# A change to a kernel

A Trainium2 kernel in raw Bass. Each change is traced through the code before it is run; then its result is given, and at the end why.

## The inputs

From the reference program:

~~~python
kernel_name = 'mk_seq_postln_d1_jaxref_r4_38a46f'
~~~

The reference program's inputs, by name, type and shape:

~~~text
L0_attn_hidden_states: float32 [2, 2048, 256]
L0_attn_Wq: float32 [256, 1024]
L0_attn_Wk: float32 [256, 128]
L0_attn_Wv: float32 [256, 128]
L0_attn_Wo: float32 [512, 256]
L0_ffn_fast_b: float32 [16, 16]
L0_ffn_w_fc: float32 [1024, 256]
L0_ffn_w_proj: float32 [256, 1024]
L0_ffn_u: float32 [1024, 16]
L0_ffn_v: float32 [16, 256]
L0_ffn_gate: float32 []
~~~

## The kernel

This version passes the check below. Parts that the changes do not touch are left out, as marked.

~~~python
from contextlib import ExitStack
import numpy as np
import concourse.bass as bass
from concourse import mybir
F32 = mybir.dt.float32
F32R = mybir.dt.float32r
ALU = mybir.AluOpType
ACT = mybir.ActivationFunctionType
AX_X = mybir.AxisListType.X
P = 128
BATCH, SEQ, HID = 2, 2048, 256
HEADS, KVH, D = 8, 2, 64
ROT = D // 4
FFN, RANK = 1024, 16
EPS = 1e-5
CHUNK = 512
NCH = SEQ // CHUNK
PAIRS = HEADS // 2
UNITS = NCH * PAIRS
STEPS = SEQ // P
# ... lines 21 to 32 stand in the diff
AHEAD = 3
PRIME = 4
def done(n):
    return n + PRIME
def attention_steps(eng, emit):
    for k in range(HEAD):
        emit(0, k)
    with eng.Fori(0, NCH - 1) as c:
        for k in range(HEAD, HEAD + PAIRS * STEPS):
# ... lines 42 to 44 left out
def first(c, p):
    return isinstance(c, int) and c == 0 and p == 0
def exists(c, p, ahead):
    return not (isinstance(c, int) and c == NCH - 1 and p + ahead >= PAIRS)
def layer_kernel(nc, x, xT, wq, wk, wv, wo, fast_bT, w_fc, w_proj, uT, v_lr, gate, tables, ident_in, out):
    ctx = ExitStack()
    with ctx:
        def sb(name, shape, dt=F32):
            return ctx.enter_context(nc.sbuf_tensor(name, shape, dt))
        def ps(name, shape):
            return ctx.enter_context(nc.psum_tensor(name, shape, F32))
        def sem(name):
            return ctx.enter_context(nc.semaphore(name))
        wqg_sb = sb("wqg_sb", [P, HC, 2 * HEADS * D])
        wk_sb = sb("wk_sb", [P, HC, P])
        wv_sb = sb("wv_sb", [P, HC, P])
        wo_sb = sb("wo_sb", [P, PAIRS, HID])
        wfcT = sb("wfcT", [P, HC, FFN])
        wpT = sb("wpT", [P, JT, HID], F32R)
        wp_scale = sb("wp_scale", [P, HID])
        ident = sb("ident", [P, P])
        ones = sb("ones", [P, D])
        gate_sb = sb("gate_sb", [P, 1])
        xT_sb = sb("xT_sb", [P, HC, SEQ])
        kab = sb("kab", [P, 2, KVH, SEQ], F32R)
        ka = kab[:, 0, :, :]
        kb = kab[:, 1, :, :]
        v_sb = sb("v_sb", [P, STEPS, P])
        qa = sb("qa", [P, PAIRS, 2, CHUNK], F32R)
        qb = sb("qb", [P, PAIRS, 2, CHUNK], F32R)
        og = sb("og", [P, UNITS, CHUNK])
        tables_sb = sb("tables_sb", [P, 2, 2, CHUNK])
        raw_sb = sb("raw_sb", [P, 2, CHUNK])
        rot_sb = sb("rot_sb", [P, 2, CHUNK])
        high_sb = sb("high_sb", [P, 2, CHUNK], F32R)
# ... lines 80 to 86 stand in the diff
        o_sb, g_sb, e_sb = oge[:, 0, :], oge[:, 1, :], oge[:, 2, :]
        stats = sb("stats", [P, TILES, 6])
        mv = sb("mv", [P, TILES, 2])
        var_eps = sb("var_eps", [P, TILES])
        std = sb("std", [P, TILES])
        rstd = sb("rstd", [P, TILES])
        scales = sb("scales", [P, 3, JT + HC])
        probs_halves = probs[:, :, :].rearrange("p r (h n) -> p r h n", h=2)
        acc_halves = acc[:, :, :].rearrange("p r (h n) -> p r h n", h=2)
# ... lines 96 to 98 left out
        high = [high_sb[:, i, :] for i in range(2)] + [acc_halves[:, i, 0, :].bitcast(F32R) for i in range(2)]
        low = [low_sb[:, i, :] for i in range(2)] + [acc_halves[:, i, 1, :].bitcast(F32R) for i in range(2)]
# ... lines 101 to 105 left out
        w_high, w_low = [ka[:, i, :].rearrange("p (h n) -> p h n", h=HC) for i in range(2)]
# ... lines 107 to 111 left out
        sq_high = qa[:, :, :, :].rearrange("p a h n -> p (a h) n")
        sq_low = qb[:, :, :, :].rearrange("p a h n -> p (a h) n")
# ... lines 114 to 121 left out
        fbT_sb = maxp[0:RANK, 0, 0:RANK]
        sc = ps("sc", [P, 4, CHUNK])
        mx = ps("mx", [P, 2, CHUNK])
        ob = ps("ob", [P, CHUNK])
        misc = ps("misc", [P, CHUNK])
        wfc_loaded = sem("wfc_loaded")
        ffn_loaded = sem("ffn_loaded")
        weights_loaded = sem("weights_loaded")
        setup_pe = sem("setup_pe")
        setup_act = sem("setup_act")
        setup_dve = sem("setup_dve")
        ones_set = sem("ones_set")
        rot_cleared = sem("rot_cleared")
        xT_loaded = sem("xT_loaded")
        tables_loaded = [sem(f"tables_loaded{i}") for i in range(SLOTS)]
        rot_placed = [sem(f"rot_placed{i}") for i in range(SLOTS)]
        placed = [sem(f"placed{i}") for i in range(SLOTS)]
        m_placed = sem("m_placed")
        xres_loaded = sem("xres_loaded")
        y_stored = sem("y_stored")
        q_ready = sem("q_ready")
        v_ready = sem("v_ready")
        max_ready = sem("max_ready")
        mt_ready = sem("mt_ready")
# ... lines 146 to 157 left out
        PE_SEMS = [q_ready, v_ready, max_ready, mt_ready, scores_ready, pv_done, den_ready, gate_ready,
# ... lines 159 to 172 left out
        maxed = sem("maxed")
        max8_done = sem("max8_done")
        m_copied = sem("m_copied")
        sum_b = sem("sum_b")
# ... lines 177 to 186 left out
        DVE_SEMS = [maxed, max8_done, m_copied, sum_b, den_used, recip_done, ln_chain, res_done, sq_split, y2_summed,
                    y2_done, var_ready, x1_done, post_done, x1t_split]
        sum_a = sem("sum_a")
# ... lines 190 to 193 left out
        POOL_SEMS = [w_split, sum_a, og_step, squared, *rope_step, *low_done]
# ... lines 195 to 197 left out
        FRONT = [("q", 0, 0, "dve"), ("k", 0, 1, "dve"), ("k", 1, 2, "pool"), ("k", 2, 3, "pool"),
                 ("k", 3, 0, "pool"), ("q", 1, 1, "pool"), ("q", 2, 0, "pool")]
        PRO = len(FRONT)
        per_batch = [sum(f[2] == slot for f in FRONT) + (UNITS - AHEAD + slot) // 2 * (slot < 2) for slot in range(SLOTS)]
        def front(s):
            return FRONT[s][2], sum(f[2] == FRONT[s][2] for f in FRONT[:s])
        def behind(p, c):
            slot = (p + 1) % 2
            return slot, sum(f[2] == slot for f in FRONT) + c * (PAIRS // 2) + p // 2
        def uses(stage, b):
            return b * per_batch[stage[0]] + stage[1]
# ... lines 209 to 217 stand in the diff
            eng.wait_ge(tables_loaded[slot], 16 * (i + 1))
            eng.tensor_tensor(raw[slot], raw[slot], table[slot][:, 0, :], ALU.mult).then_inc(rope_step[slot], 1)
            eng.tensor_tensor(rot[slot], rot[slot], table[slot][:, 1, :], ALU.mult).then_inc(rope_step[slot], 1)
        def rope_add(eng, stage, b):
            slot, i = stage[0], uses(stage, b)
            eng.wait_ge(rope_step[slot], done(3 * i + 2))
            eng.tensor_tensor(raw[slot], raw[slot], rot[slot], ALU.add).then_inc(rope_step[slot], 1)
        def rope_low(eng, stage, b):
            slot, i = stage[0], uses(stage, b)
# ... lines 227 to 236 stand in the diff
                eng.wait_ge(den_ready, done(b * UNITS + c * PAIRS + p - 1))
                ops.tensor_tensor(total, probs[:, (k - 1) % RING, cols], part, ALU.add).then_inc(summed, 2)
            elif t > 1:
                eng.wait_ge(probs_ready, done(n + 1))
                eng.wait_ge(summed, done(n))
                ops.tensor_tensor(total, total, part, ALU.add).then_inc(summed, 1)
        FRONT_BANKS = [misc, ob]
        MAX_PAIRS = [mx[:, :, :], sc[:, 2:4, :]]
        ROTARY_ROWS = slice(0, P, 4)
        block = ctx.enter_context(nc.Block())
        @block.sync
        def _(sp):
            sp.sem_inc(m_placed, 16)
            sp.sem_inc(y_stored, 16)
            for slot in range(SLOTS):
                sp.sem_inc(placed[slot], 96)
            sp.dma_start(wfc_nat, w_fc.rearrange("(j p) c -> p j c", p=P)).then_inc(wfc_loaded, 16)
            for dst, src in (
                    (fbT_sb, fast_bT), (v_lr_sb, v_lr), (gate_sb[:, :], gate), (uT_sb, uT), (ident[:, :], ident_in),
                    (wp_nat, w_proj.rearrange("(h p) j -> p h j", p=P))):
                sp.dma_start(dst, src).then_inc(ffn_loaded, 16)
            sp.dma_start(xT_sb[:, :, :], xT_v[:, :, 0:SEQ]).then_inc(xT_loaded, 16)
            for dst, src in (
# ... lines 260 to 263 left out
                sp.dma_start(dst, src).then_inc(weights_loaded, 16)
            def load_tables(stage, b, chunk, rows=slice(None)):
                slot = stage[0]
                sp.wait_ge(low_done[slot], done(uses(stage, b)))
                sp.dma_start(table[slot][rows], tables[rows, bass.ds(chunk, 1), :, :].rearrange("p a b n -> p (a b) n"))\
                  .then_inc(tables_loaded[slot], 16)
            def swap_rows(stage, number, b):
                slot = stage[0]
                sp.wait_ge(q_copied, done(b * STAGES + number + 1))
                for to, frm in ((0, 4), (4, 0)):
                    sp.dma_start(rot[slot][to::8], raw[slot][frm::8]).then_inc(rot_placed[slot], 16)
            def place(stage, b, targets):
                slot = stage[0]
# ... lines 277 to 294 stand in the diff
                    unit = b * UNITS + c * PAIRS + p
                    if t == 2 and has_q(c, p):
                        load_tables(behind(p, c), b, c + (p + AHEAD) // PAIRS, ROTARY_ROWS)
                    if t == 6 and has_q(c, p):
                        swap_rows(behind(p, c), PRO + c * PAIRS + p, b)
                    if t == 14 and has_q(c, p):
                        place(behind(p, c), b, q_targets((p + AHEAD) % PAIRS))
                    if t == 13 and exists(c, p, 1):
                        place_max(b, c, p + 1)
                return emit
# ... lines 305 to 311 stand in the diff
                                ROTARY_ROWS if FRONT[s][2] < 2 else slice(None))
                def front_swap(s):
                    swap_rows(front(s), s, b)
                def front_place(s):
                    what, n = FRONT[s][0:2]
                    place(front(s), b, k_targets(n) if what == "k" else q_targets(n))
                front_swap(0)
                front_swap(1)
                front_tables(2)
# ... lines 321 to 337 left out
                attention_steps(sp, step(b))
                def load_residual(c):
                    n = b * NCH + c
                    if c == 0:
                        sp.wait_ge(og_step, done(2 * UNITS * (b + 1)))
                    sp.wait_ge(res_done, done(n * TILES))
                    sp.dma_start(xres, x_tiles[:, n, :, :]).then_inc(xres_loaded, 16)
                load_residual(0)
                with sp.If(b < BATCH - 1):
                    sp.wait_ge(gate_ready, done((b + 1) * UNITS))
                    sp.dma_start(xT_sb[:, :, :], xT_v[:, :, SEQ:2 * SEQ]).then_inc(xT_loaded, 16)
                    for slot in range(2):
                        sp.dma_start(table[slot][ROTARY_ROWS], tables[ROTARY_ROWS, 0, :, :])\
                          .then_inc(tables_loaded[slot], 16)
                load_residual(1)
                for c in range(NCH):
                    n = b * NCH + c
                    sp.wait_ge(post_done, done(n + 1))
                    sp.dma_start(out_tiles[:, n, :, :], yout).then_inc(y_stored, 16)
                    if c + 2 < NCH:
                        load_residual(c + 2)
            sp.wait_ge(y_stored, 16 * (BATCH * NCH + 1))
        @block.tensor
        def _(pe):
# ... lines 362 to 366 left out
            for j in range(JT):
                mm = nc.tensor.matmul(sc[:, j // 2, (j % 2) * HID:(j % 2 + 1) * HID],
                                      uT_sb[:, j * P:(j + 1) * P], bv_sb, start=True, stop=True)
            mm.then_inc(setup_pe, 1)
            pe.wait_ge(setup_dve, 1)
            banks = [mx[:, 0, :], mx[:, 1, :], ob[:, :], misc[:, :]]
            for h in range(HC):
                for j in range(JT):
                    tr = nc.tensor.transpose(banks[2 * h + j // 4][:, (j % 4) * P:(j % 4 + 1) * P],
                                             wfc_w[:, j, h * P:(h + 1) * P], ident[:, :])
            tr.then_inc(setup_pe, 1)
            pe.wait_ge(setup_dve, 2)
            for j in range(JT):
                for h in range(HC):
# ... lines 381 to 387 stand in the diff
            mm.then_inc(setup_pe, 1)
            pe.wait_ge(setup_act, 3)
            def project(w, col, chunk, semaphore, bank=misc):
                for h in range(HC):
                    mm = nc.tensor.matmul(bank[:, :], w[:, h, col:col + P],
                                          xT_sb[:, h, bass.ds(chunk * CHUNK, CHUNK)],
                                          start=(h == 0), stop=(h == HC - 1))
                mm.then_inc(semaphore, 1)
            def v_group(g, b):
                if g >= 2:
                    pe.wait_ge(v_copied, done(b * TILES + g - 1))
                for i in range(TILES):
                    tile = g * TILES + i
                    for h in range(HC):
# ... lines 402 to 417 stand in the diff
            def scores(b, c, k):
                p, t = k // STEPS, k % STEPS
                n = (b * UNITS + c * PAIRS) * STEPS + k
                keys, kv = slice(t * P, (t + 1) * P), p % PAIRS // 2
                if t == 0:
                    pe.wait_ge(m_placed, 16 * (b * UNITS + c * PAIRS + p + 2))
                pe.wait_ge(probs_ready, done(n - 1))
                for hd in range(2):
# ... lines 426 to 433 stand in the diff
                n = (b * UNITS + c * PAIRS) * STEPS + k
                kv = p % PAIRS // 2
                pe.wait_ge(probs_ready, done(n + 1))
                if t == 0:
                    pe.wait_ge(o_copied, done(b * UNITS + c * PAIRS + p))
                for hd in range(2):
                    mm = nc.tensor.matmul(ob[hd * D:(hd + 1) * D, :], v_sb[:, t, kv * D:(kv + 1) * D],
                                          probs[:, k % RING, hd * CHUNK:(hd + 1) * CHUNK],
                                          start=(t == 0), stop=(t == STEPS - 1))
                mm.then_inc(pv_done, 1)
            def denominators(b, c, p):
                unit = b * UNITS + c * PAIRS + p
                pe.wait_ge(sum_a, done((unit + 1) * STEPS))
                pe.wait_ge(sum_b, done((unit + 1) * STEPS))
                for hd in range(2):
                    mm = nc.tensor.matmul(misc[hd * D:(hd + 1) * D, :], ones[:, :],
                                          acc[:, p % 2, hd * CHUNK:(hd + 1) * CHUNK], start=True, stop=True)
                mm.then_inc(den_ready, 1)
            def step(b):
                def emit(c, k):
# ... lines 454 to 467 stand in the diff
                    if t == 1 and not first(c, p):
                        pe.wait_ge(gate_copied, done(unit))
                        denominators(b, c, p - 1)
                    if t == 5 and has_q(c, p):
                        if first(c, p):
                            pe.wait_ge(m_copied, done(unit + 1))
                        else:
                            pe.wait_ge(den_used, done(unit))
                        project(wqg_sb, (p + AHEAD) % PAIRS * P, c + (p + AHEAD) // PAIRS, q_ready)
                    if t == 11 and exists(c, p, 1):
                        if has_q(c, p):
                            pe.wait_ge(q_copied, done(b * STAGES + c * PAIRS + PRO + p + 1))
                        else:
                            pe.wait_ge(den_used, done(unit))
                        max_transpose(b, c, p + 1)
                    if t == 13:
                        if exists(c, p, 1):
                            pe.wait_ge(m_copied, done(unit + 2))
# ... lines 486 to 493 stand in the diff
                if c >= 2:
                    pe.wait_ge(x1t_split, done((n - 1) * HC))
                for h in range(HC):
                    for p in range(PAIRS):
                        mm = nc.tensor.matmul(sc[:, h, :], wo_sb[:, p, h * P:(h + 1) * P],
                                              og[:, c * PAIRS + p, :], start=(p == 0), stop=(p == PAIRS - 1))
                    mm.then_inc(attn_ready, 1)
            def output_transposes(n):
                pe.wait_ge(attn_copied, done((n + 1) * HC))
                pe.wait_ge(res_done, done(n * TILES))
                for i in range(TILES):
                    for h in range(HC):
                        tr = nc.tensor.transpose(sc[:, 2 + i // 2, (i % 2) * HID + h * P:(i % 2) * HID + (h + 1) * P],
# ... lines 507 to 509 left out
            def x1_transposes(n, x1, attention_copies):
                pe.wait_ge(x1_done, done((n + 1) * TILES))
                pe.wait_ge(attn_copied, done(attention_copies))
                for h in range(HC):
                    for i in range(TILES):
                        tr = nc.tensor.transpose(sc[:, h, i * P:(i + 1) * P], x1[:, i, h * P:(h + 1) * P], ident[:, :])
                    tr.then_inc(x1t_ready, 1)
            def ffn_up(n):
                for j in range(JT):
# ... lines 519 to 522 left out
                    for w, x1t in ((w_high, x1_high), (w_low, x1_high), (w_high, x1_low)):
                        for h in range(HC):
                            if j == 0 and w is w_high:
                                pe.wait_ge(x1t_copied if x1t is x1_high else x1t_split, done(n * HC + h + 1))
                            mm = nc.tensor.matmul(mx[:, j % 2, :], w[:, h, j * P:(j + 1) * P], x1t[:, h, :],
                                                  start=(w is w_high and x1t is x1_high and h == 0),
                                                  stop=(x1t is x1_low and h == HC - 1))
                    mm.then_inc(ffn1_ready, 1)
            def ffn_down(n, hidden_tiles):
                for j in hidden_tiles:
# ... lines 533 to 535 left out
                    for i in range(TILES):
                        bank = (ob if i < 2 else misc)[:, (i % 2) * HID:(i % 2 + 1) * HID]
                        for part in (sq_high, sq_low):
                            mm = nc.tensor.matmul(bank, part[:, j, i * P:(i + 1) * P], wpT[:, j, :],
                                                  start=(j == 0 and part is sq_high and i % 2 == 0),
                                                  stop=(j == JT - 1 and part is sq_low and i % 2 == 1))
                        if j == JT - 1 and i % 2:
                            mm.then_inc(ffn2_ready, 1)
            with pe.Fori(0, BATCH) as b:
                pe.wait_ge(xT_loaded, 16 * (b + 1))
                pe.wait_ge(y2_done, done(b * NCH * TILES))
                pe.wait_ge(weights_loaded, 16 * 4)
                def front_project(s):
                    what, n = FRONT[s][0:2]
                    if s >= 2:
                        pe.wait_ge(q_copied, done(b * STAGES + s - 1))
                    if what == "k":
                        project(wk_sb, 0, n, q_ready, FRONT_BANKS[s % 2])
# ... lines 554 to 565 stand in the diff
                        pe.wait_ge(placed[0], placed_before(front(0), b, 1))
                    pe.wait_ge(placed[FRONT[s][2]], placed_before(front(s), b, 1))
                    for i in range(TILES * n, TILES * (n + 1)):
                        front_pair(0, i)
                for s in range(PRO - 1):
                    front_project(s)
                v_group(0, b)
                v_group(1, b)
                front_maxima(0)
                v_group(2, b)
                front_maxima(1)
                v_group(3, b)
                front_project(PRO - 1)
                front_maxima(2)
                front_maxima(3)
                stage = front(5)
                pe.wait_ge(placed[stage[0]], placed_before(stage, b, 1))
                for i in range(2):
# ... lines 584 to 594 stand in the diff
                first_n = b * NCH
                output_projection(first_n, 0)
                output_transposes(first_n)
                output_projection(first_n + 1, 1)
                x1_transposes(first_n, x1s[0], (first_n + 2) * HC)
                pe.wait_ge(w_split, done(4 * (b + 1)))
                for c in range(NCH):
                    ffn_up(first_n + c)
                    if c + 1 < NCH:
                        output_transposes(first_n + c + 1)
                    if c + 2 < NCH:
                        if c + 2 == NCH - 1:
                            pe.wait_ge(og_step, done(2 * UNITS * (b + 1)))
# ... lines 608 to 613 left out
        def _(act):
# ... lines 615 to 619 left out
            for h in range(HC):
                for q, bank in enumerate(([mx[:, 0, :], mx[:, 1, :]], [ob[:, :], misc[:, :]])[h]):
                    last = nc.scalar.copy(wfcT[:, h, q * CHUNK:(q + 1) * CHUNK], bank)
            last.then_inc(setup_act, 1)
            act.wait_ge(setup_pe, 4)
            for q in range(4):
                nc.scalar.copy(wpT[:, 2 * q:2 * q + 2, :], sc[:, q, :].rearrange("p (a c) -> p a c", a=2))
# ... lines 627 to 636 left out
            def round_stage(stage, b):
# ... lines 638 to 642 left out
                nc.scalar.copy(high[slot], raw[slot]).then_inc(rounded[slot], 1)
            def copy_v(g, b):
                act.wait_ge(v_ready, done(b * TILES + g + 1))
                nc.scalar.copy(v_sb[:, g * TILES:(g + 1) * TILES, :],
                               sc[:, g % 2, :].rearrange("p (a c) -> p a c", a=TILES)).then_inc(v_copied, 1)
            def copy_o(b, c, p):
                unit = b * UNITS + c * PAIRS + p
                act.wait_ge(pv_done, done((unit + 1) * STEPS))
                act.wait_ge(og_step, done(2 * unit))
                nc.scalar.copy(o_sb, ob[:, :]).then_inc(o_copied, 1)
            def step(b):
                def emit(c, k):
                    p, t = k // STEPS, k % STEPS
                    unit = b * UNITS + c * PAIRS + p
                    n = (b * UNITS + c * PAIRS) * STEPS + k
                    act.wait_ge(scores_ready, done(n + 1))
                    act.wait_ge(pv_done, done(n + 1 - RING))
                    act.wait_ge(sum_a, done(n + 1 - RING))
                    act.wait_ge(sum_b, done(n + 1 - RING))
                    nc.scalar.activation(probs[:, k % RING, :].rearrange("p (h n) -> p h n", h=2),
                                         sc[:, 2 * (k % 2):2 * (k % 2) + 2, :], ACT.Exp,
                                         scale=float(D) ** -0.5).then_inc(probs_ready, 1)
# ... lines 665 to 668 left out
                    if t == 14:
                        act.wait_ge(gate_ready, done(unit + 1))
                        act.wait_ge(og_step, done(2 * unit))
# ... lines 672 to 676 left out
            def copy_attention(n):
                act.wait_ge(tr_ready, done(2 * n))
                for h in range(HC):
                    act.wait_ge(attn_ready, done(n * HC + h + 1))
                    nc.scalar.copy(attnT[:, h, :], sc[:, h, :]).then_inc(attn_copied, 1)
# ... lines 682 to 684 left out
            def copy_x1(n):
                act.wait_ge(ffn1_ready, done(n * JT))
                for h in range(HC):
                    act.wait_ge(x1t_ready, done(n * HC + h + 1))
                    nc.scalar.copy(x1_high[:, h, :], sc[:, h, :]).then_inc(x1t_copied, 1)
            def relu(n, j):
                act.wait_ge(sq_split, done(n * JT + j + 1 - len(relu_ring)))
                act.wait_ge(ffn1_ready, done(n * JT + j + 1))
                nc.scalar.activation(relu_ring[j % 4], mx[:, j % 2, :], ACT.Relu).then_inc(relu_done, 1)
# ... lines 694 to 698 left out
            with act.Fori(0, BATCH) as b:
# ... lines 700 to 722 left out
                for q in range(4):
                    h, cols = q // 2, slice(q % 2 * CHUNK, (q % 2 + 1) * CHUNK)
# ... lines 725 to 744 left out
        def _(pool):
            for s in POOL_SEMS:
                pool.sem_inc(s, PRIME)
            def gated(b, c, p):
                unit = b * UNITS + c * PAIRS + p
                pool.wait_ge(recip_done, done(PARTS * (unit + 1)))
                nc.gpsimd.tensor_tensor(e_sb, e_sb, g_sb, ALU.mult).then_inc(og_step, 1)
                pool.wait_ge(og_step, done(2 * unit + 1))
                pool.wait_ge(o_copied, done(unit + 1))
                nc.gpsimd.tensor_tensor(og[:, c * PAIRS + p, :], o_sb, e_sb, ALU.mult)\
                  .then_inc(og_step, 1)
# ... lines 756 to 762 stand in the diff
                        rope(nc.gpsimd, behind(p, c), b)
                    if t == 8 and has_q(c, p):
                        rope_add(nc.gpsimd, behind(p, c), b)
# ... lines 766 to 771 stand in the diff
                    if FRONT[s][3] == "pool":
                        rope(nc.gpsimd, front(s), b)
                        rope_add(nc.gpsimd, front(s), b)
                        rope_low(nc.gpsimd, front(s), b)
                attention_steps(pool, step(b))
                for q in range(4):
                    h, cols = q // 2, slice(q % 2 * CHUNK, (q % 2 + 1) * CHUNK)
                    pool.wait_ge(w_rounded, done(4 * b + q + 1))
                    nc.gpsimd.tensor_tensor(w_low[:, h, cols], wfcT[:, h, cols], w_high[:, h, cols].bitcast(F32),
                                            ALU.subtract).then_inc(w_split, 1)
                gated(b, NCH - 1, PAIRS - 1)
                with pool.Fori(0, NCH) as c:
                    n = b * NCH + c
                    for j in range(JT):
                        pool.wait_ge(relu_done, done(n * JT + j + 1))
                        square = relu_ring[j % 4]
                        nc.gpsimd.tensor_tensor(square, square, square, ALU.mult).then_inc(squared, 1)
        @block.vector
# ... lines 790 to 796 stand in the diff
            def link(ins):
                chain[0] += 1
                ins.then_inc(ln_chain, 1)
                dve.wait_ge(ln_chain, done(chain[0]))
            full, half, neg = scales[:, 0, :], scales[:, 1, :], scales[:, 2, :]
            def thresholds(cols, w, count):
                link(nc.vector.tensor_reduce(full[:, cols], w, AX_X, ALU.add, apply_absolute_value=True))
                link(nc.vector.tensor_scalar(full[:, cols], full[:, cols], 1.0 / count, 1e-5, ALU.mult, ALU.max))
                nc.vector.tensor_scalar(half[:, cols], full[:, cols], 0.5, None, ALU.mult)
                link(nc.vector.tensor_scalar(neg[:, cols], full[:, cols], -0.5, None, ALU.mult))
            def below(dst, w, q):
                return nc.vector.tensor_scalar(dst, w, neg[:, q:q + 1], None, ALU.is_lt)
            def above_less_below(dst, w, q):
                return nc.vector.scalar_tensor_tensor(out=dst, in0=w, scalar=half[:, q:q + 1], in1=dst,
                                                      op0=ALU.is_gt, op1=ALU.subtract)
            dve.wait_ge(wfc_loaded, 16)
            thresholds(slice(0, JT), wfc_nat, HID)
# ... lines 814 to 820 left out
            for j in range(JT):
                last = nc.vector.scalar_tensor_tensor(
                    out=wfc_w[:, j, :], in0=wfc_w[:, j, :], scalar=full[:, j:j + 1],
                    in1=sc[:, j // 2, (j % 2) * HID:(j % 2 + 1) * HID], op0=ALU.mult, op1=ALU.add)
            last.then_inc(setup_dve, 1)
            dve.wait_ge(ffn_loaded, 16 * 6)
            thresholds(slice(JT, JT + HC), wp_nat, FFN)
            for h in range(HC):
                last = below(wp_w[:, h, :], wp_nat[:, h, :], JT + h)
                nc.vector.tensor_scalar(wp_scale[:, h * P:(h + 1) * P], ident[:, :],
                                        full[:, JT + h:JT + h + 1], None, ALU.mult)
            link(last)
# ... lines 833 to 849 stand in the diff
            def copy_max(b, c, p):
                unit = b * UNITS + c * PAIRS + p
                dve.wait_ge(mt_ready, done(unit + 1))
                dve.wait_ge(m_placed, 16 * (unit + 1))
                nc.vector.tensor_scalar(mrow[:, :], misc[0:2 * TILES, 0:P], -1.0, None, ALU.mult)\
                  .then_inc(m_copied, 1)
            def fold_denominator(b, c, p):
                unit = b * UNITS + c * PAIRS + p
                dve.wait_ge(den_ready, done(unit + 1))
                dve.wait_ge(gate_copied, done(unit + 1))
                nc.vector.scalar_tensor_tensor(out=e_sb, in0=e_sb, scalar=1.0, in1=misc[:, :],
                                               op0=ALU.add, op1=ALU.mult).then_inc(den_used, 1)
            def reciprocal(b, c, p, q):
                unit, cols = b * UNITS + c * PAIRS + p, slice(q * CHUNK // PARTS, (q + 1) * CHUNK // PARTS)
                if q == 0:
                    dve.wait_ge(den_used, done(unit + 1))
                nc.vector.reciprocal(e_sb[:, cols], e_sb[:, cols]).then_inc(recip_done, 1)
            def step(b):
# ... lines 868 to 888 stand in the diff
            LN_LINKS = 2 * TILES + 2
            setup_links = chain[0]
            def variances(count, src):
                base = setup_links + count * LN_LINKS
                end = TILES - 1
                nc.vector.bn_stats(stats[:, 0, :], src[:, 0, :]).then_inc(ln_chain, 1)
                for i in range(end):
                    dve.wait_ge(ln_chain, done(base + 2 * i + 1))
                    nc.vector.bn_stats(stats[:, i + 1, :], src[:, i + 1, :]).then_inc(ln_chain, 1)
# ... lines 898 to 903 left out
            def normalise(count, src, dst, signal):
# ... lines 905 to 907 left out
                for i in range(TILES):
                    last = nc.vector.tensor_scalar(dst[:, i, :], src[:, i, :], mv[:, i, 0:1], rstd[:, i:i + 1],
                                                   ALU.subtract, ALU.mult)
                    if signal is not None:
                        last.then_inc(signal, 1)
                return last
            def first_norm(n, c, count):
                dve.wait_ge(xres_loaded, 16 * (n + 1))
                for i in range(TILES):
                    if i % 2 == 0:
                        dve.wait_ge(tr_ready, done(2 * n + i // 2 + 1))
                    nc.vector.tensor_tensor(y1[:, i, :], sc[:, 2 + i // 2, (i % 2) * HID:(i % 2 + 1) * HID],
# ... lines 920 to 938 left out
            def split_x1(n):
                dve.wait_ge(ffn1_ready, done(n * JT))
                for h in range(HC):
                    dve.wait_ge(x1t_copied, done(n * HC + h + 1))
                    nc.vector.tensor_tensor(x1_low[:, h, :], sc[:, h, :], x1_high[:, h, :].bitcast(F32),
                                            ALU.subtract).then_inc(x1t_split, 1)
            def split_square(n, j):
                dve.wait_ge(sq_rounded, done(n * JT + j + 1))
                nc.vector.tensor_tensor(sq_low[:, j, :], relu_ring[j % 4], sq_high[:, j, :].bitcast(F32),
                                        ALU.subtract).then_inc(sq_split, 1)
            with dve.Fori(0, BATCH) as b:
                nc.vector.memset(probs[:, 3, :], 0.0).then_inc(rot_cleared, 1)
# ... lines 951 to 960 stand in the diff
                        rope_add(nc.vector, front(s), b)
# ... lines 962 to 971 stand in the diff
                attention_steps(dve, step(b))
                fold_denominator(b, NCH - 1, PAIRS - 1)
                for q in range(PARTS):
                    reciprocal(b, NCH - 1, PAIRS - 1, q)
                count = 2 * NCH * b
                first_norm(b * NCH, 0, count)
                for c in range(NCH):
                    n = b * NCH + c
# ... lines 980 to 990 left out
def has_q(c, p):
    return not (isinstance(c, int) and c == NCH - 1 and p >= 1)
def raw_words(ap):
    return ap.bitcast(F32)
def head_order():
    half, rest = ROT // 2, list(range(ROT, D))
    order = []
    for i in range(half):
        order += [i] + rest[6 * i:6 * i + 3] + [half + i] + rest[6 * i + 3:6 * i + 6]
    return np.array(order)
def rotary_tables():
# ... lines 1002 to 1004 left out
    for base in (0, D):
        first_half, second_half = slice(base, base + D, 8), slice(base + 4, base + D, 8)
        cos[first_half] = cos[second_half] = np.cos(angle)
        sin[first_half], sin[second_half] = -np.sin(angle), np.sin(angle)
    return np.stack([t.reshape(P, NCH, CHUNK) for t in (cos, sin)], axis=2)
def kernel(**inputs):
# ... lines 1011 to 1015 left out
    columns = np.concatenate([h * D + order for h in range(HEADS)] + [np.arange(HEADS * D, 2 * HEADS * D)])
    arrays = {
        "x": x, "xT": x.T, "wq": a["L0_attn_Wq"][:, columns], "wk": a["L0_attn_Wk"][:, columns[:KVH * D]], "wv": a["L0_attn_Wv"],
        "wo": a["L0_attn_Wo"], "fast_bT": a["L0_ffn_fast_b"].T, "w_fc": a["L0_ffn_w_fc"],
        "w_proj": a["L0_ffn_w_proj"], "uT": a["L0_ffn_u"].T, "v_lr": a["L0_ffn_v"],
        "gate": np.broadcast_to(a["L0_ffn_gate"].reshape(1, 1), (P, 1)),
# ... lines 1022 to 1025 left out
    aps = {k: nc.dram_tensor(f"in_{k}", v.shape, mybir.dt.from_np(v.dtype), kind="ExternalInput").ap()
# ... lines 1027 to 1031 left out
~~~

## The check

Each version is built for the chip and then run in the instruction-level simulator with its race detector on. The run must end, and the outputs must be finite and agree with the reference within bounds. A version can fail by a data race, a semaphore race, a deadlock, NaN or inf, wrong values, a read of memory that it has not written, or a refusal by the build. The simulator fills memory that was never written with NaN and refuses most reads of bytes that still belong to an earlier tile.

## Change 1, to the kernel above

~~~diff
--- before.py
+++ after.py
@@ -21,12 +21,12 @@
 HC = HID // P
 KEYCH = SEQ // CHUNK
 TILES = CHUNK // P
-MAXES = 2 * TILES * KEYCH
+PASSES = TILES * KEYCH
 JT = FFN // P
 STAGES = NCH + UNITS
 RING = 4
 SLOTS = 4
-LEAD = 12
+LEAD = 6
 HEAD = 12
 RECIP_STEPS = (4, 5, 8, 10)
 PARTS = len(RECIP_STEPS)
@@ -80,7 +80,7 @@
         low_sb = sb("low_sb", [P, 2, CHUNK], F32R)
         probs = sb("probs", [P, RING, 2 * CHUNK])
         acc = sb("acc", [P, 2, 2 * CHUNK])
-        maxp = sb("maxp", [P, 2, MAXES])
+        maxp = sb("maxp", [P, 2, 2 * PASSES])
         max8 = sb("max8", [P, 2 * TILES])
         mrow = sb("mrow", [2 * TILES, P], F32R)
         oge = sb("oge", [P, 3, CHUNK])
@@ -209,9 +209,7 @@
         def placed_before(stage, b, more=0):
             slot, local = stage
             local = local + more
-            k_at = [f[0] for f in FRONT if f[2] == slot].index("k")
-            k_counted = not isinstance(local, int) or local > k_at
-            return 96 + 96 * local - 32 * k_counted + b * (96 * per_batch[slot] - 32)
+            return 96 * (1 + local + b * per_batch[slot])
         def rope(eng, stage, b):
             slot, i = stage[0], uses(stage, b)
             eng.wait_ge(rot_placed[slot], 32 * (i + 1))
@@ -227,10 +225,12 @@
             eng.wait_ge(rounded[slot], done(i + 1))
             eng.wait_ge(placed[slot], placed_before(stage, b))
             eng.tensor_tensor(low[slot], raw[slot], high[slot].bitcast(F32), ALU.subtract).then_inc(low_done[slot], 1)
-        def add_exponentials(eng, ops, b, c, k, hd, summed):
+        def add_exponentials(eng, ops, b, c, k, hd, summed, after=None):
             p, t = k // STEPS, k % STEPS
             n = (b * UNITS + c * PAIRS) * STEPS + k
             cols = slice(hd * CHUNK, (hd + 1) * CHUNK)
+            if after is not None and t >= 1:
+                eng.wait_ge(after, done(n + 1))
             total, part = acc[:, p % 2, cols], probs[:, k % RING, cols]
             if t == 1:
                 eng.wait_ge(probs_ready, done(n + 1))
@@ -277,18 +277,17 @@
                 sp.wait_ge(low_done[slot], done(uses(stage, b) + 1))
                 for part, hd, dst in targets:
                     src = raw_words(part[slot][hd * D:(hd + 1) * D])
-                    if len(dst.shape) == 3:
-                        src = src.unsqueeze(1).broadcast_to([D, 2, CHUNK])
                     sp.dma_start(raw_words(dst), src).then_inc(placed[slot], 16)
             def k_targets(n):
                 keys = slice(n * CHUNK, (n + 1) * CHUNK)
-                return [t for g in range(KVH) for t in ((high, g, kab[0:D, :, g, keys]), (low, g, ka[D:P, g, keys]))]
+                return [t for g in range(KVH) for t in (
+                    (high, g, ka[0:D, g, keys]), (low, g, ka[D:P, g, keys]), (high, g, kb[D:P, g, keys]))]
             def q_targets(slot):
                 return [t for hd in range(2) for t in (
-                    (high, hd, qa[0:D, slot, hd, :]), (high, hd, qa[D:P, slot, hd, :]), (low, hd, qb[0:D, slot, hd, :]))]
+                    (high, hd, qa[0:D, slot, hd, :]), (high, hd, qa[D:P, slot, hd, :]), (low, hd, qb[D:P, slot, hd, :]))]
             def place_max(b, c, p):
                 sp.wait_ge(m_copied, done(b * UNITS + c * PAIRS + p + 1))
-                sp.dma_start(raw_words(qb[D:D + 1, p % PAIRS, :, :]), raw_words(mrow[:, :])).then_inc(m_placed, 16)
+                sp.dma_start(raw_words(qb[0:1, p % PAIRS, :, :]), raw_words(mrow[:, :])).then_inc(m_placed, 16)
             def step(b):
                 def emit(c, k):
                     p, t = k // STEPS, k % STEPS
@@ -305,7 +304,7 @@
             for slot in range(2):
                 load_tables((slot, 0), 0, 0)
             with sp.Fori(0, BATCH) as b:
-                sp.wait_ge(ones_set, 3)
+                sp.wait_ge(ones_set, 5)
                 sp.wait_ge(y2_summed, done(b * NCH))
                 def front_tables(s):
                     load_tables(front(s), b, FRONT[s][1] if FRONT[s][0] == "k" else 0,
@@ -381,7 +380,7 @@
                     tr = nc.tensor.transpose(sc[:, j // 2, (j % 2) * HID + h * P:(j % 2) * HID + (h + 1) * P],
                                              wp_w[:, h, j * P:(j + 1) * P], ident[:, :])
             pe.wait_ge(setup_act, 2)
-            pe.wait_ge(ones_set, 3)
+            pe.wait_ge(ones_set, 5)
             for i in range(2):
                 mm = nc.tensor.matmul(misc[i * D:(i + 1) * D, 0:HID], ones[:, :], wp_scale[:, :],
                                       start=True, stop=True)
@@ -402,16 +401,20 @@
                         mm = nc.tensor.matmul(sc[:, g % 2, i * P:(i + 1) * P], xT_sb[:, h, tile * P:(tile + 1) * P],
                                               wv_sb[:, h, :], start=(h == 0), stop=(h == HC - 1))
                 mm.then_inc(v_ready, 1)
+            def pass_of_two_heads(banks, pair, j):
+                queries = slice(j % TILES * P, (j % TILES + 1) * P)
+                keys = slice(j // TILES * CHUNK, (j // TILES + 1) * CHUNK)
+                nc.tensor.matmul(banks[:, 0, :], qa[0:D, pair, 0, queries], ka[0:D, pair // 2, keys],
+                                 start=True, stop=True)
+                return nc.tensor.matmul(banks[:, 1, :], qa[D:P, pair, 1, queries], kb[D:P, pair // 2, keys],
+                                        start=True, stop=True)
             def row_max(b, c, p, j):
-                kc, hd, st = j // (2 * TILES), j // TILES % 2, j % TILES
                 unit = b * UNITS + c * PAIRS + p
                 if j == 0 and not first(c, p):
                     stage = behind(p - AHEAD, c)
                     pe.wait_ge(placed[stage[0]], placed_before(stage, b, 1))
-                pe.wait_ge(maxed, done(unit * MAXES + j - 1))
-                nc.tensor.matmul(mx[:, j % 2, :], qa[:, p % PAIRS, hd, st * P:(st + 1) * P],
-                                 ka[:, p % PAIRS // 2, kc * CHUNK:(kc + 1) * CHUNK],
-                                 start=True, stop=True).then_inc(max_ready, 1)
+                pe.wait_ge(maxed, done(unit * PASSES + j))
+                pass_of_two_heads(mx, p % PAIRS, j).then_inc(max_ready, 1)
             def max_transpose(b, c, p):
                 pe.wait_ge(max8_done, done(b * UNITS + c * PAIRS + p + 1))
                 nc.tensor.transpose(misc[0:2 * TILES, 0:P], max8[:, :], ident[:, :]).then_inc(mt_ready, 1)
@@ -426,8 +429,8 @@
                     nc.tensor.matmul(sc[:, 2 * (k % 2) + hd, :], ka[:, kv, keys], qa[:, p % PAIRS, hd, :],
                                      start=True, stop=False)
                 for hd in range(2):
-                    mm = nc.tensor.matmul(sc[:, 2 * (k % 2) + hd, :], kb[0:D + 1, kv, keys],
-                                          qb[0:D + 1, p % PAIRS, hd, :], start=False, stop=True)
+                    mm = nc.tensor.matmul(sc[:, 2 * (k % 2) + hd, :], kb[:, kv, keys],
+                                          qb[:, p % PAIRS, hd, :], start=False, stop=True)
                 mm.then_inc(scores_ready, 1)
             def weighted_v(b, c, k):
                 p, t = k // STEPS, k % STEPS
@@ -454,14 +457,15 @@
                     p, t = k // STEPS, k % STEPS
                     unit = b * UNITS + c * PAIRS + p
                     def look_ahead(j):
-                        ahead = 1 + j // MAXES
+                        ahead = 1 + j // PASSES
                         if exists(c, p, ahead):
-                            row_max(b, c, p + ahead, j % MAXES)
+                            row_max(b, c, p + ahead, j % PASSES)
+                    if t % 2 == 0:
+                        look_ahead(LEAD + t)
                     if not (isinstance(c, int) and c == NCH - 1 and k == PAIRS * STEPS - 1):
                         scores(b, c, k + 1)
-                    look_ahead(LEAD + 2 * t)
-                    if t % 2 == 0:
-                        look_ahead(LEAD + 2 * t + 1)
+                    if t % 2:
+                        look_ahead(LEAD + t)
                     if t % 2:
                         weighted_v(b, c, k - 1)
                         weighted_v(b, c, k)
@@ -486,8 +490,6 @@
                         else:
                             pe.wait_ge(den_used, done(unit))
                         project(wqg_sb, HEADS * D + p % PAIRS * P, c, gate_ready)
-                    if t % 2:
-                        look_ahead(LEAD + 2 * t + 1)
                 return emit
             def output_projection(n, c):
                 pe.wait_ge(attn_copied, done(n * HC))
@@ -554,12 +556,8 @@
                     else:
                         project(wqg_sb, n * P, 0, q_ready, FRONT_BANKS[s % 2])
                 def front_pair(p, i):
-                    pe.wait_ge(maxed, done((b * UNITS + p) * MAXES + (2 * (i - 1) if p or i else 0)))
-                    for half in range(2):
-                        hd, st, n = i % TILES // 2, i % 2 * 2 + half, i // TILES
-                        mm = nc.tensor.matmul(MAX_PAIRS[i % 2][:, half, :], qa[:, p, hd, st * P:(st + 1) * P],
-                                              ka[:, p // 2, n * CHUNK:(n + 1) * CHUNK], start=True, stop=True)
-                    mm.then_inc(max_ready, 2)
+                    pe.wait_ge(maxed, done((b * UNITS + p) * PASSES + (i - 1 if p or i else 0)))
+                    pass_of_two_heads(MAX_PAIRS[i % 2], p, i).then_inc(max_ready, 1)
                 def front_maxima(n):
                     s = [f[0:2] for f in FRONT].index(("k", n))
                     if n == 0:
@@ -584,11 +582,11 @@
                     front_pair(1, i)
                 pe.wait_ge(q_copied, done(b * STAGES + PRO))
                 max_transpose(b, 0, 0)
-                for i in range(2, LEAD // 2):
+                for i in range(2, LEAD):
                     front_pair(1, i)
                 pe.wait_ge(v_copied, done((b + 1) * TILES))
                 scores(b, 0, 0)
-                pe.wait_ge(maxed, done((b * UNITS + 1) * MAXES + LEAD))
+                pe.wait_ge(maxed, done((b * UNITS + 1) * PASSES + LEAD))
                 attention_steps(pe, step(b))
                 pe.wait_ge(gate_copied, done((b + 1) * UNITS))
                 denominators(b, NCH - 1, PAIRS - 1)
@@ -756,7 +754,7 @@
             def step(b):
                 def emit(c, k):
                     p, t = k // STEPS, k % STEPS
-                    add_exponentials(pool, nc.gpsimd, b, c, k, 0, sum_a)
+                    add_exponentials(pool, nc.gpsimd, b, c, k, 0, sum_a, sum_b)
                     if t == 11 and not first(c, p):
                         gated(b, c, p - 1)
                     if t == 7 and has_q(c, p):
@@ -766,6 +764,7 @@
                     if t == 12 and has_q(c, p):
                         rope_low(nc.gpsimd, behind(p, c), b)
                 return emit
+            nc.gpsimd.memset(qb[0:D, :, :, :].bitcast(F32), 0.0).then_inc(ones_set, 1)
             with pool.Fori(0, BATCH) as b:
                 pool.wait_ge(y_stored, 16 * (NCH * b + 1))
                 for s in range(PRO):
@@ -790,7 +789,9 @@
         def _(dve):
             for s in DVE_SEMS:
                 dve.sem_inc(s, PRIME)
-            nc.vector.memset(kb[D:D + 1, :, :].bitcast(F32), 1.0).then_inc(ones_set, 1)
+            nc.vector.memset(kb[0:D, :, :].bitcast(F32), 0.0).then_inc(ones_set, 1)
+            dve.wait_ge(ones_set, 1)
+            nc.vector.memset(kb[0:1, :, :].bitcast(F32), 1.0).then_inc(ones_set, 1)
             nc.vector.memset(rot_sb[:, :, :], 0.0).then_inc(ones_set, 1)
             nc.vector.memset(ones[:, :], 1.0).then_inc(ones_set, 1)
             chain = [0]
@@ -833,17 +834,18 @@
             for h in range(HC):
                 last = above_less_below(wp_w[:, h, :], wp_nat[:, h, :], JT + h)
             last.then_inc(setup_dve, 1)
+            def two_columns(p, j):
+                column = j % TILES * KEYCH + j // TILES
+                return maxp[:, p % 2, column:column + PASSES + 1:PASSES]
             def reduce_max(b, c, p, j):
                 unit = b * UNITS + c * PAIRS + p
                 if j == 0:
                     dve.wait_ge(max8_done, done(unit - 1))
-                dve.wait_ge(max_ready, done(unit * MAXES + j + 1))
-                column = j % (2 * TILES) * KEYCH + j // (2 * TILES)
-                nc.vector.tensor_reduce(maxp[:, p % 2, column:column + 1], mx[:, j % 2, :], AX_X, ALU.max)\
-                  .then_inc(maxed, 1)
+                dve.wait_ge(max_ready, done(unit * PASSES + j + 1))
+                nc.vector.tensor_reduce(two_columns(p, j), mx[:, :, :], AX_X, ALU.max).then_inc(maxed, 1)
             def final_max(b, c, p):
                 unit = b * UNITS + c * PAIRS + p
-                dve.wait_ge(maxed, done((unit + 1) * MAXES))
+                dve.wait_ge(maxed, done((unit + 1) * PASSES))
                 dve.wait_ge(mt_ready, done(unit))
                 nc.vector.tensor_reduce(max8[:, :], maxp[:, p % 2, :].rearrange("p (q k) -> p q k", k=KEYCH),
                                         AX_X, ALU.max).then_inc(max8_done, 1)
@@ -868,21 +870,17 @@
                 def emit(c, k):
                     p, t = k // STEPS, k % STEPS
                     def look_ahead(j):
-                        ahead = 1 + j // MAXES
+                        ahead = 1 + j // PASSES
                         if exists(c, p, ahead):
-                            reduce_max(b, c, p + ahead, j % MAXES)
-                            if j == MAXES - 1:
+                            reduce_max(b, c, p + ahead, j % PASSES)
+                            if j == PASSES - 1:
                                 final_max(b, c, p + 1)
-                    look_ahead(LEAD + 2 * t)
-                    if t % 2 == 0:
-                        look_ahead(LEAD + 2 * t + 1)
+                    look_ahead(LEAD + t)
                     add_exponentials(dve, nc.vector, b, c, k, 1, sum_b)
                     if t == 2 and not first(c, p):
                         fold_denominator(b, c, p - 1)
                     if t in RECIP_STEPS and not first(c, p):
                         reciprocal(b, c, p - 1, RECIP_STEPS.index(t))
-                    if t % 2:
-                        look_ahead(LEAD + 2 * t + 1)
                     if t == 12 and exists(c, p, 1):
                         copy_max(b, c, p + 1)
                 return emit
@@ -951,10 +949,8 @@
                 def front_reduce(p, i):
                     if i == 0:
                         dve.wait_ge(max8_done, done(b * UNITS + p - 1))
-                    dve.wait_ge(max_ready, done((b * UNITS + p) * MAXES + 2 * (i + 1)))
-                    column = i % TILES * 2 * KEYCH + i // TILES
-                    nc.vector.tensor_reduce(maxp[:, p, column:column + KEYCH + 1:KEYCH], MAX_PAIRS[i % 2], AX_X, ALU.max)\
-                      .then_inc(maxed, 2)
+                    dve.wait_ge(max_ready, done((b * UNITS + p) * PASSES + i + 1))
+                    nc.vector.tensor_reduce(two_columns(p, i), MAX_PAIRS[i % 2], AX_X, ALU.max).then_inc(maxed, 1)
                 for s in range(PRO):
                     if FRONT[s][3] == "dve":
                         rope(nc.vector, front(s), b)
@@ -962,10 +958,10 @@
                         if FRONT[s][2] >= 2:
                             dve.wait_ge(y_stored, 16 * (NCH * b + 1))
                         rope_low(nc.vector, front(s), b)
-                for i in range(MAXES // 2):
+                for i in range(PASSES):
                     front_reduce(0, i)
                 final_max(b, 0, 0)
-                for i in range(LEAD // 2):
+                for i in range(LEAD):
                     front_reduce(1, i)
                     if i == 0:
                         copy_max(b, 0, 0)
~~~

### Trace

1. The diff, hunk by hunk.
- Constants: `MAXES` (32) becomes `PASSES` (16); `LEAD` 12 becomes 6.
- `maxp` is `2 * PASSES`, still 32 columns.
- `placed_before` is now linear, 96 per stage.
- `add_exponentials` gains `after`, used by Pool with `sum_b`.
- Placement: k goes to `ka[0:D]`, `ka[D:P]`, `kb[D:P]`; low q goes to `qb[D:P]`; the max row goes to `qb[0:1]`.
- `ones_set` waits on sync and PE go from 3 to 5.
- PE: `pass_of_two_heads` uses two K=64 matmuls into two banks; `row_max`, the K=128 second scores matmul, the look-ahead order and `front_pair` change.
- Pool: a new memset of `qb[0:D]` increments `ones_set`.
- DVE: memset `kb[0:D]` to 0, a wait on `ones_set`, memset `kb[0:1]` to 1; `two_columns`, `reduce_max`, the look-ahead and the front reductions change.

2. `placed` counts. The start gives 96. `k_targets` now has 2 groups × 3 DMAs = 6 × 16 = 96, and `q_targets` has 2 heads × 3 = 96. The value before local stage 0 of batch 0 is 96, and after it 192. `96 * (1 + local + b * per_batch[slot])` gives the same. Closed.

3. Arithmetic of scores. `ka`·`qa` gives (k_high + k_low)·q_high. In `kb`·`qb`, rows 64–127 give k_high·q_low, row 0 gives 1·(−max), and rows 1–63 should give 0. Does `qb` stay zero there? `sq_low` views `qb`, and `split_square` overwrites all its rows in each batch. In batch 1 rows 1–63 hold finite remainders, but the same rows of `kb` are 0, so they add 0. Row 0 is rewritten by `place_max` before `pe.wait_ge(m_placed, ...)` lets each unit go. The printed views `w_high` and `w_low` touch only `ka`. Several alias lines are left out, so nothing is said about other views.

4. Max passes. `pass_of_two_heads` multiplies partitions 0–63 of `qa` and `ka` for head 0, and partitions 64–127 of `qa` and `kb` for head 1. Each pair of operands starts on the same partition, 0 or 64, and the outputs are different banks. The Trainium skill forbids two row tiles in one bank at once; here row tile 0 writes bank 0 and row tile 64 writes bank 1. The maximum uses only high parts, which only shifts the exponent and cancels in the softmax. The single increment is on the second matmul; the Trainium skill's TensorE page says matmuls complete in program order, so it covers the first.

5. `maxed` and `max_ready` counts. Pass j of unit u waits `maxed` ≥ done(16u + j), so all earlier reductions have read `mx`. DVE waits `max_ready` ≥ done(16u + j + 1). In front, unit 0 has 16 passes and unit 1 has 6; PE then waits for 16 + 6 = 22. Step t=0 starts at j = 6, t=9 does j = 15 and `final_max`, t=10 does pass 0 of the pair two ahead, and t=15 does j = 21, its pass 5. The next unit starts at 6 again. Front pass i waits for i − 1 reductions, and the two bank pairs alternate: pass 2 in `mx` waits for 1, which is pass 0. Consistent.

6. `two_columns`: j=0 gives columns 0 and 16; j=5 gives 1·4 + 1 = 5 and 21; j=15 gives 15 and 31. The slice end 15 + 17 = 32 is inside `maxp`. The (q k) view with k=4 then has q = hd·4 + st, as `mrow` needs. Closed.

7. Pool behind DVE. Pool waits `sum_b` ≥ done(n + 1) for t ≥ 1. DVE adds 2 at t=1 and 1 afterwards, so after step n it has n + 1. Could this close a cycle? DVE at t=1 waits `den_ready` of the previous pair. PE's `denominators` for it needs `sum_a` of the previous unit, which Pool reaches from `sum_b` values already given. DVE at t=10 needs pass 0 of unit p+2, whose `placed` wait is for the stage that Pool finished at t=12 of the previous unit. PE's look-ahead precedes `denominators` at t=1, so DVE gets its pass first. No cycle.

8. `ones_set`. Incrementers: one on Pool's memset of `qb[0:D]`, and four on DVE (zero of `kb[0:D]`, one of `kb[0:1]`, `rot_sb`, `ones`). The total is 5, so the sync and PE waits for 5 need every increment. They hold.

9. The added DVE wait: `nc.vector.memset(kb[0:D, :, :].bitcast(F32), 0.0).then_inc(ones_set, 1)`, then `dve.wait_ge(ones_set, 1)`, then the memset of `kb[0:1]` to 1.0. The two memsets overlap on partition 0, and the wait is there to order them. Whose increment brings the value to 1? Pool's statement `nc.gpsimd.memset(qb[0:D, :, :, :].bitcast(F32), 0.0).then_inc(ones_set, 1)` stands before Pool's batch loop, after only its primings.

10. Does anything order Pool's increment after the DVE wait? Pool's printed lines up to it hold only `pool.sem_inc(s, PRIME)` and definitions, with no wait on DVE. DVE waits for nothing on Pool either. Both memsets cover 64 partitions × 4096 fp32 elements (4·2·512 for `qb`, 2·2048 for `kb`), so their finishes are close: Pool may come first at 1.2 GHz against 0.96 GHz. Value 1 is thus reachable by Pool's increment alone while the DVE zero fill still runs. The wait does not identify its producer.

11. Consequence. The wait can be met by either of two unordered increments, which is a semaphore race in itself. Where Pool meets it, the overlapping memsets have no semaphore order between them. The DVE's flush between instructions is, by the Trainium skill's VectorE page, no data-visibility fence. A data race on `kb[0:1]` is therefore the secondary reading. Values would probably be right in program order.

12. Weighing. Counts, banks, indices, arithmetic and the cross-engine order of steps 2 to 8 close as far as the printed lines go. The fault is `dve.wait_ge(ones_set, 1)`, at the very start of the DVE program and present on every schedule as an ambiguous wait. The forecast is a semaphore race reported at that wait, with a data race on the two `kb` memsets as the nearest alternative.

Verdict before the run: it fails with a semaphore race (chance of passing: 9 in 100).

### Result

The version failed with a semaphore race.

~~~text
SemaphoreRace: DVE (I-6553) waits for semaphore $106 ones_set >= 1, which can be met by Pool (I-5351) (incremented it to 1) and also by DVE (I-6551) (incremented it to 2): on hardware the wait may pass after either.
~~~

## Trying a fix

Steps 9 to 11 found this fault. In the message, DVE I-6553 is `dve.wait_ge(ones_set, 1)`, Pool I-5351 the `qb[0:D]` memset and DVE I-6551 the `kb[0:D]` zero fill; $106 is `ones_set`. The zero fill needs a semaphore of its own, leaving four increments for the sync and PE waits.

~~~diff
--- before.py
+++ after.py
@@ -132,4 +132,5 @@
         setup_dve = sem("setup_dve")
         ones_set = sem("ones_set")
+        kb_cleared = sem("kb_cleared")
         rot_cleared = sem("rot_cleared")
         xT_loaded = sem("xT_loaded")
@@ -305,5 +306,5 @@
                 load_tables((slot, 0), 0, 0)
             with sp.Fori(0, BATCH) as b:
-                sp.wait_ge(ones_set, 5)
+                sp.wait_ge(ones_set, 4)
                 sp.wait_ge(y2_summed, done(b * NCH))
                 def front_tables(s):
@@ -381,5 +382,5 @@
                                              wp_w[:, h, j * P:(j + 1) * P], ident[:, :])
             pe.wait_ge(setup_act, 2)
-            pe.wait_ge(ones_set, 5)
+            pe.wait_ge(ones_set, 4)
             for i in range(2):
                 mm = nc.tensor.matmul(misc[i * D:(i + 1) * D, 0:HID], ones[:, :], wp_scale[:, :],
@@ -790,6 +791,6 @@
             for s in DVE_SEMS:
                 dve.sem_inc(s, PRIME)
-            nc.vector.memset(kb[0:D, :, :].bitcast(F32), 0.0).then_inc(ones_set, 1)
-            dve.wait_ge(ones_set, 1)
+            nc.vector.memset(kb[0:D, :, :].bitcast(F32), 0.0).then_inc(kb_cleared, 1)
+            dve.wait_ge(kb_cleared, 1)
             nc.vector.memset(kb[0:1, :, :].bitcast(F32), 1.0).then_inc(ones_set, 1)
             nc.vector.memset(rot_sb[:, :, :], 0.0).then_inc(ones_set, 1)
~~~

Only the zero fill increments `kb_cleared`, so the wait before the memset of `kb[0:1]` names its producer. `ones_set` now receives one increment from Pool and three from DVE; both waits for 4 count them all, and the `kb[0:1]` increment follows the completed zero fill. One more semaphore is needed. The main risk is a fault hidden so far, likeliest an unprinted view that shares `qb` or `kb` with the setup, yet a pass is likely. Chance of passing: 83 in 100.

The patched version passed the check.

The pass confirms that the ambiguous wait was the only fault this check reports; the patched version was not run on a chip. The patch cures the fault: the wait on `kb_cleared` now orders the two overlapping fills, since only the zero fill can meet it, and no part of the change is given up. Its cost is one semaphore. Moving Pool's increment to a semaphore of its own would also do, if sync and PE waited on that too.

## Why change 1 failed

An increment that a wait does not count, and that is large enough to stand in for one that it counts, is harmless only when it is ordered after the wait or after the increments that the wait counts. Pool's was neither. Before the change DVE alone incremented `ones_set`, and its waits asked for all 3.

On a chip (not run), if Pool finishes first, the wait orders nothing between two DVE memsets that overlap on partition 0. The Trainium skill says DVE's drain is no data-visibility fence, but what it measures is read-after-write; for two overlapping writes it states no outcome. Damage to the row of ones is therefore possible, not shown.

The trace in hindsight. The forecast was right, for the real cause. Steps 8 to 10 decided it, and the message confirms step 10. One side remark is false: step 7 says that DVE at t=1 waits `den_ready` of the previous pair, but `done(b * UNITS + c * PAIRS + p - 1)` there covers only up to the pair before that one, and the previous pair's is awaited at t=2 in `fold_denominator`. The forecast does not rest on it. Step 11's data race is neither reported nor excluded by this message; the patched version removes its cause with `kb_cleared`. The pass of the patched version bears out, for the simulator, the counts, the zero rows and Pool's wait on `sum_b`. Step 3 left some alias lines unread.

To carry over. For each wait for at least a count, look for increments of the same semaphore that the wait does not mean to count. Such an increment is safe when it is ordered after the wait, or after the increments that the wait counts. When it is ordered after neither and is large enough, it can stand in for one of them, and the wait does not show that its intended producer has finished.
